# A change to a kernel

A Trainium2 kernel in Tile for eight cores. Each change is traced through the code before it is run; then its result is given, and at the end why.

## The inputs

From the reference program:

~~~python
kernel_name = 'mk_early_fusion_d1_tok_img1024_r4_37cdb2'
~~~

The reference program's inputs, by name, type and shape, before any split over the cores:

~~~text
x: bfloat16 [4, 5, 128, 128]
txt: bfloat16 [4, 512, 256]
L0_tok_W: bfloat16 [320, 256]
L0_tok_gamma: bfloat16 [256]
L0_attn_norm_w: bfloat16 [256]
L0_attn_Wq: bfloat16 [256, 1024]
L0_attn_Wkv: bfloat16 [256, 2048]
L0_attn_Wout: bfloat16 [1024, 256]
L0_attn_Wg: bfloat16 [256, 16]
L0_ffn_gate_w: bfloat16 [256, 8]
L0_ffn_w1: bfloat16 [8, 256, 1024]
L0_ffn_w2: bfloat16 [8, 1024, 256]
~~~

## The kernel

This version passes the check below. Parts that the changes do not touch are left out, as marked.

~~~python
from contextlib import ExitStack
import concourse.bass as bass
import concourse.tile as tile
from concourse import mybir
from concourse.libnrt import PhysicalAddress, logical_to_physical_core_id
from concourse.masks import make_identity
from concourse.replica_groups import get_dma_mask_from_physical
BF = mybir.dt.bfloat16
FH = mybir.dt.float16
F32 = mybir.dt.float32
ACTF = mybir.ActivationFunctionType
ALU = mybir.AluOpType
AX = mybir.AxisListType
PSUM = bass.MemoryType.PSUM
ORDERED = {mybir.EngineType.PE, mybir.EngineType.DVE, mybir.EngineType.Activation}
POOL = mybir.EngineType.Pool
SP = mybir.EngineType.SP
P = 128
NT = 6
NCORES = 8
SLOTS = 192
EPS = 1e-5
RMS_EPS = 1.1920928955078125e-07
CHUNKS = ((0, 2), (2, 4), (4, 6))
SHIFT, SAFE_MIN, SAFE_MAX = 18.0, 1e-30, 1e30
SCORE = 100.0
def input_shard_spec():
    b = ("core_a", "core_b")
    return {
        "x": (b, None, None, None),
        "txt": (b, None, None),
        "L0_attn_Wq": (None, "hbm"),
        "L0_attn_Wout": ("hbm", None),
        "L0_attn_Wg": (None, "hbm"),
        "L0_ffn_w1": ("hbm", None, None),
        "L0_ffn_w2": ("hbm", None, None),
    }
def on_act(e, j):
    return e % 2 == 0 if j >= NT - 2 else True
def rank_of(arm):
    return arm.logical % NCORES
def route(arm, rank):
    logical = arm.logical - arm.logical % NCORES + rank
    phys = logical_to_physical_core_id(logical, arm.node_id_4, trn_type="TRN2")
    pa = PhysicalAddress.from_phys(phys, node_id=arm.node_id_4)
    return pa.pnc, pa.rid, get_dma_mask_from_physical(int(arm) % 128, phys)
def kernel(tc: tile.TileContext, ins: dict, outs: list) -> None:
    with ExitStack() as est:
        Kernel(tc, ins, outs[0], est).run()
class Kernel:
    def __init__(self, tc, ins, out, est):
        self.tc, self.nc, self.ins, self.out, self.est = tc, tc.nc, ins, out, est
        self.cp = est.enter_context(tc.tile_pool(name="const", bufs=1))
        self.wp = est.enter_context(tc.tile_pool(name="work", bufs=3))
        self.groups = [list(range(NCORES))]
    def run(self):
        tc, cp = self.tc, self.cp
        self.recv = cp.tile([P, NT, 256], FH, name="recv")
        self.recv2 = cp.tile([P, NT, 256], FH, name="recv2")
        self.fin = cp.tile([P, 4, NT, 256], BF, name="fin")
        self.flags = cp.tile([P, NCORES, 16], F32, name="flags")
        self.nc.vector.memset(self.recv2[:].rearrange("p j c -> p (j c)").bitcast(F32), 0.0)
        shared = [self.recv[:], self.recv2[:], self.fin[:], self.flags[:]]
        self.true_max = False
        with tc.collective(replica_groups=self.groups, shared_outs=shared, sems=NT + 2 * len(CHUNKS) + 1) as cc:
            self.cc = cc
            self.loads()
# ... lines 68 to 72 left out
    def again(self):
        tc, nc, cp = self.tc, self.nc, self.cp
        self.true_max = True
        self.unlimit = cp.tile([P, 1], F32, name="unlimit")
        nc.vector.reciprocal(out=self.unlimit[:], in_=self.limit[:])
        nc.vector.tensor_scalar(out=self.unlimit[:], in0=self.unlimit[:], scalar1=0.125, scalar2=None, op0=ALU.mult)
        self.headsel = cp.tile([8, 8, P], BF, name="headsel")
        nc.gpsimd.memset(self.headsel[:], 1.0)
        nc.gpsimd.affine_select(
            out=self.headsel[:], in_=self.headsel[:], compare_op=ALU.is_equal, fill=0.0, base=0,
            pattern=[[-1, 8], [0, P]], channel_multiplier=1,
        )
        shared = [self.recv[:], self.recv2[:], self.fin[:]]
        with tc.collective(replica_groups=self.groups, shared_outs=shared, sems=NT + 2 * len(CHUNKS)) as cc:
            self.cc = cc
            self.layer()
    def layer(self):
        tc = self.tc
        with tc.tile_pool(name="ps_a", bufs=4, space=PSUM) as sp, tc.tile_pool(
            name="ps_m", bufs=2, space=PSUM
        ) as mp, tc.tile_pool(name="ps_g", bufs=2, space=PSUM) as gp, tc.tile_pool(name="pt", bufs=22) as ptp:
            self.sp, self.mp, self.gp, self.ptp = sp, mp, gp, ptp
            if not self.true_max:
                self.alloc()
            with tc.manual_schedule(engines=ORDERED):
                self.stages()
        with tc.tile_pool(name="ep", bufs=1, reuse_waits="tile") as ep:
            self.moe(ep)
    def stages(self):
        fast = not self.true_max
        groups = [(i, g) for i in range(NT) for g in range(i + 1)]
        slots = [[] for _ in range(len(groups) + 12)]
        for i in range(NT):
            first, last = i * (i + 1) // 2, i * (i + 1) // 2 + i
            for slot, step, args in (
                (first + (i + 2) // 2, self.values, (i, 0)),
                (last + 1, self.values, (i, 1)),
                (last + 3, self.turn_values, (i,)),
                (last + 4, self.project, (i,)),
                (last + 8, self.residual, (i,)),
                (last + 9, self.turn_residual, (i,)),
                (last + 10, self.gate, (i,)),
                (last + 11, self.keys, (i,)),
                (last + 13, self.turn_keys, (i,)),
                (last + 14, self.keep_keys, (i,)),
            ):
                if slot < len(groups):
                    slots[slot].append((step, args))
        self.blk = [{} for _ in range(NT)]
        self.kept = {}
        if fast:
            self.tokens()
        else:
            self.scores(*groups[0])
            self.scores(*groups[1])
        for n in range(len(groups)):
            if n + 2 < len(groups):
                self.scores(*groups[n + 2])
            for step, args in slots[n]:
                step(*args)
            if fast and n == 4:
                self.late_consts()
        l = NT - 1
        self.values(l, 1)
        self.turn_keys(l - 2)
        self.compare(0)
        self.turn_values(l)
        self.keep_keys(l - 2)
        self.residual(l - 1)
        self.compare(1)
        self.project(l)
        self.turn_residual(l - 1)
        self.count(0)
        self.gate(l - 1)
        self.compare(2)
        self.keys(l - 1)
        self.count(1)
        self.turn_keys(l - 1)
        self.compare(3)
        self.residual(l)
        self.keep_keys(l - 1)
        self.turn_residual(l)
        self.count(2)
        self.gate(l)
        self.count(3)
        self.compare(l - 1)
        self.keys(l)
        self.turn_keys(l)
        self.keep_keys(l)
        self.count(l - 1)
        self.compare(l)
        if fast:
            self.send_check()
        self.count(l)
        for i in range(NT):
            self.normal(i)
    def limiter(self):
        nc, cp, wp = self.nc, self.cp, self.wp
        ps = self.mp.tile([P, 2], F32, name="misc")
        nc.tensor.matmul(ps[:], lhsT=self.onesf[:], rhs=self.squares[:], start=True, stop=True)
        tot = wp.tile([P, 2], F32, name="tot")
        nc.vector.tensor_copy(out=tot[:], in_=ps[:])
        prod = wp.tile([P, 1], F32, name="prod")
        nc.vector.tensor_scalar(
            out=prod[:], in0=tot[:, 0:1], scalar1=tot[:, 1:2], scalar2=1e-30, op0=ALU.mult, op1=ALU.add
        )
        nc.gpsimd.tensor_tensor(out=prod[:], in0=prod[:], in1=self.mhalf[:, 0:1], op=ALU.pow)
        self.limit = cp.tile([P, 1], F32, name="limit")
        nc.vector.tensor_scalar(
            out=self.limit[:], in0=prod[:], scalar1=32.0 * SCORE, scalar2=1.0, op0=ALU.mult, op1=ALU.min
        )
    def send_check(self):
        nc, wp, cc = self.nc, self.wp, self.cc
        l = self.lall[:].rearrange("p i h -> p (i h)")
        ok = wp.tile([P, 2, NT * 8], F32, name="ok")
        nc.vector.tensor_scalar(out=ok[:, 0], in0=l, scalar1=SAFE_MIN, scalar2=None, op0=ALU.is_ge)
        nc.vector.scalar_tensor_tensor(
            out=ok[:, 1], in0=l, scalar=SAFE_MAX, in1=ok[:, 0], op0=ALU.is_le, op1=ALU.mult
        )
        mine = wp.tile([P, 16], F32, name="mine")
        nc.vector.memset(mine[:], 0.0)
        nc.vector.tensor_reduce(out=mine[:, 0:1], in_=ok[:, 1], axis=AX.X, op=ALU.min)
        nc.vector.scalar_tensor_tensor(
            out=mine[:, 0:1], in0=self.limit[:], scalar=1.0, in1=mine[:, 0:1], op0=ALU.is_ge, op1=ALU.mult
        )
        cc.remote_dma_broadcast_einops(
            self.flags[:], mine[:], remote_sem=cc.sems[NT + 2 * len(CHUNKS)], repeat="R p f -> S p R f"
        )
    def read_check(self, pool):
        nc, cp, wp, cc = self.nc, self.cp, self.wp, self.cc
        cc.wait_inc(cc.sems[NT + 2 * len(CHUNKS)], 16, acquire=[self.flags[:]])
        ok = wp.tile([P, 1], BF, name="okall")
        nc.vector.tensor_reduce(out=ok[:], in_=self.flags[:, :, 0], axis=AX.X, op=ALU.min)
        ps = pool.tile([1, 1], F32, name="pg")
        nc.tensor.matmul(ps[:], lhsT=ok[:], rhs=self.ones[:, 0:1], start=True, stop=True)
        self.flag = cp.tile([1, 1], mybir.dt.int32, name="flag")
        nc.vector.tensor_scalar(out=self.flag[:], in0=ps[:], scalar1=P - 0.5, scalar2=None, op0=ALU.is_lt)
    def minus_max(self, i):
        nc, wp, tok, nb = self.nc, self.wp, slice(i * P, (i + 1) * P), i + 1
        neg = wp.tile([P, 8], BF, name="neg")
        for h in range(8):
            m, r = h // 2, slice(64 * (h % 2), 64 * (h % 2) + 64)
            mx = wp.tile([P, 3], F32, name="rowmax")
            nc.vector.memset(mx[:], -3.0e38)
            for c in range(0, i, 4):
                n = min(4, i - c) * P
                ps = self.sp.tile([P, 512], F32, name="sps")
                nc.tensor.matmul(
                    ps[:, 0:n], lhsT=self.qT[r, m, tok], rhs=self.kT[r, m, c * P : c * P + n], start=True, stop=True
                )
                nc.vector.tensor_reduce(out=mx[:, c // 4 : c // 4 + 1], in_=ps[:, 0:n], axis=AX.X, op=ALU.max)
            ps = self.sp.tile([P, P], F32, name="sps")
            nc.tensor.matmul(ps[:], lhsT=self.qT[r, m, tok], rhs=self.kT[r, m, tok], start=True, stop=True)
            own = wp.tile([P, P], F32, name="diag")
            nc.vector.tensor_copy(out=own[:], in_=ps[:])
            nc.gpsimd.affine_select(
                out=own[:], in_=own[:], compare_op=ALU.is_ge, fill=-3.0e38, base=0, pattern=[[-1, P]],
                channel_multiplier=1,
            )
            nc.vector.tensor_reduce(out=mx[:, 2:3], in_=own[:], axis=AX.X, op=ALU.max)
            nc.vector.tensor_reduce(out=neg[:, h : h + 1], in_=mx[:], axis=AX.X, op=ALU.max, negate=True)
        ps = self.mp.tile([8, P], BF, name="misc")
        nc.tensor.transpose(ps[:], neg[:], self.identb[:])
        rows = wp.tile([8, P], BF, name="negT")
        nc.vector.tensor_copy(out=rows[:], in_=ps[:])
        return rows
    def loads(self):
        nc, ins, cp = self.nc, self.ins, self.cp
        x = ins["x"]
        self.x3 = x3 = cp.tile([40, 2048], BF, name="x3")
        def image(c, eng):
            eng.dma_start(
                out=x3[c * 8 : (c + 1) * 8, :].rearrange("p (i w) -> p i w", i=16),
                in_=x[0, c].rearrange("(i p) w -> p i w", p=8),
            )
        self.txt_sb = cp.tile([P, 4, 256], BF, name="txt_sb")
        nc.gpsimd.dma_start(out=self.txt_sb[:], in_=ins["txt"][0].rearrange("(j p) d -> p j d", p=P))
        self.tokw = cp.tile([40, 8, 256], BF, name="tokw")
        nw = cp.tile([P, 2], BF, name="nw")
        self.gamma = cp.tile([P, 256], BF, name="gamma")
        wq = cp.tile([P, 2, 512], BF, name="wq")
        wk = cp.tile([P, 2, 512], BF, name="wk")
        wv = cp.tile([P, 2, 512], BF, name="wv")
        wg = cp.tile([P, 2, 8], BF, name="wg")
# ... lines 257 to 270 left out
        self.warm = cp.tile([P, 1], F32, name="warm0")
        nc.vector.memset(self.warm[:], 0.0)
        self.nw, self.nwf = nw, cp.tile([P, 2], F32, name="nwf")
        self.raw = {"q": wq, "k": wk, "v": wv, "g": wg}
        self.w16 = {n: cp.tile([P, 2, 8 if n == "g" else 512], FH, name="w16" + n) for n in "qkvg"}
        self.squares = cp.tile([P, 2], F32, name="squares")
        self.wo = cp.tile([P, 4, 256], BF, name="wo")
        nc.sync.dma_start(out=self.wo[:], in_=ins["L0_attn_Wout"].rearrange("(k p) d -> p k d", p=P))
        self.gw = cp.tile([P, 2, 8], BF, name="gw")
# ... lines 280 to 282 left out
        self.w1 = cp.tile([P, 4, 2, 1024], BF, name="w1")
        self.w2 = cp.tile([P, 4, 8, 256], BF, name="w2")
# ... lines 285 to 287 left out
    def fold(self, name):
        nc = self.nc
        src, dst = self.raw[name], self.w16[name]
        for k in range(2):
            w = self.nwf[:, k : k + 1]
            if name in "qv":
                nc.scalar.activation(out=dst[:, k], in_=src[:, k], func=ACTF.Copy, scale=w)
            else:
                eng = nc.vector if name == "k" else nc.gpsimd
                eng.tensor_scalar(out=dst[:, k], in0=src[:, k], scalar1=w, scalar2=None, op0=ALU.mult)
    def square(self, name):
        sq, n = self.wp.tile([P, 2, 256], FH, name="sq"), "qk".index(name)
        self.nc.scalar.activation(
            out=sq[:], in_=self.w16[name][:, :, ::2], func=ACTF.Square, accum_out=self.squares[:, n : n + 1]
        )
    def consts(self):
        nc, cp = self.nc, self.cp
        self.mhalf = cp.tile([P, 4], F32, name="mhalf")
        nc.gpsimd.memset(self.mhalf[:], -0.5)
        self.onesf = cp.tile([P, P], F32, name="onesf")
        nc.gpsimd.memset(self.onesf[:], 1.0)
        self.ident = cp.tile([P, P], FH, name="ident")
        make_identity(nc, self.ident[:])
        self.vv = cp.tile([P, NT, 8, 65], FH, name="vv")
        nc.gpsimd.memset(self.vv[:, :, :, 64:65], 2.0)
        self.kk = cp.tile([P, NT, 2, 4, 32], FH, name="kk")
        nc.vector.memset(self.kk[:], 1.0)
        nc.gpsimd.memset(self.kk[:, :, 1, :, 2:4], -1.0)
        self.kT2 = cp.tile([P, 2, NT * P], FH, name="kT2")
        tie = cp.tile([P, 2, 4, 32], BF, name="tie")
        nc.gpsimd.memset(tie[:], 2.0**-16)
        pidx = cp.tile([P, 4], F32, name="pidx")
        nc.gpsimd.iota(pidx[:], [[0, 4]], base=0, channel_multiplier=1, allow_small_or_imprecise_dtypes=True)
        for n, sign in ((0, 1.0), (1, -1.0)):
            nc.gpsimd.tensor_scalar(
                out=tie[:, n, :, n], in0=pidx[:], scalar1=sign * 2.0**-16, scalar2=None, op0=ALU.mult
            )
        self.tie = tie
        self.tieT = cp.tile([P, 2, P], BF, name="tieT")
        self.mean256 = cp.tile([P, P], BF, name="mean256")
        nc.gpsimd.memset(self.mean256[:], 1.0 / 256)
        self.identb = cp.tile([P, P], BF, name="identb")
        make_identity(nc, self.identb[:])
        self.iota = cp.tile([P, SLOTS], BF, name="iota")
        nc.gpsimd.iota(
            self.iota[:], [[1, SLOTS]], base=0, channel_multiplier=0, allow_small_or_imprecise_dtypes=True
        )
        self.alpha = cp.tile([P, 2, 4], F32, name="alpha")
        self.beta = cp.tile([P, NT, 4], F32, name="beta")
        nc.gpsimd.memset(self.alpha[:], 0.5)
        nc.gpsimd.memset(self.alpha[:, 1, 1::2], 1.0)
        for j in range(NT):
            for e0 in range(2):
                later = sum(64 if on_act(e0, k) else 128 for k in range(j + 1, NT))
                nc.gpsimd.memset(self.beta[:, j, e0::2], (64.0 * (j + 1) if on_act(e0, j) else 0.0) - 1.0 + later)
        self.ones = cp.tile([P, 2], BF, name="ones")
        nc.gpsimd.memset(self.ones[:, 0:1], 1.0)
        nc.gpsimd.memset(self.ones[:, 1:2], 0.5)
    def norm_stats(self, srcs, name, bias, scale):
        nc, wp, n = self.nc, self.wp, len(srcs)
        mv = wp.tile([P, n, 2], F32, name=name + "_mv")
        st = wp.tile([P, n, 6], F32, name=name + "_st")
        for k, src in enumerate(srcs):
            nc.vector.bn_stats(out=st[:, k], in_=src)
        for k in range(n):
            nc.vector.bn_aggr(out=mv[:, k], in_=st[:, k])
        ve = wp.tile([P, n], F32, name=name + "_ve")
        nc.vector.tensor_scalar(out=ve[:], in0=mv[:, :, 1], scalar1=scale, scalar2=bias, op0=ALU.mult, op1=ALU.add)
        rs = wp.tile([P, n], F32, name=name + "_rs")
        nc.gpsimd.tensor_tensor(out=rs[:], in0=ve[:], in1=self.mhalf[:, 0:n], op=ALU.pow)
        return [(mv[:, k, 0:1], rs[:, k : k + 1]) for k in range(n)]
    def mean_var(self, src, name, mv=None):
        nc, wp = self.nc, self.wp
        st = wp.tile([P, 6], F32, name=name + "_st")
        nc.vector.bn_stats(out=st[:], in_=src)
        if mv is None:
            mv = wp.tile([P, 2], F32, name=name + "_mv")[:]
        nc.vector.bn_aggr(out=mv, in_=st[:])
        return mv
    def normalize(self, out, src, mean, rstd):
        self.nc.vector.tensor_scalar(
            out=out, in0=src, scalar1=mean, scalar2=rstd, op0=ALU.subtract, op1=ALU.mult
        )
    def transpose2(self, dst, src, pool, name):
        nc = self.nc
        tp = pool.tile([P, 2, P], FH, name=name)
        for k in range(2):
            nc.tensor.transpose(tp[:, k], src[:, k * P : (k + 1) * P], self.ident[:])
        nc.vector.tensor_copy(out=dst, in_=tp[:])
    def tokens(self):
        nc, cp = self.nc, self.cp
        h0i = cp.tile([P, 2, 256], F32, name="h0i")
# ... lines 380 to 382 left out
        for j in range(2):
            hp = self.sp.tile([P, 256], F32, name="sps")
# ... lines 385 to 421 left out
        for j, (mv, st) in enumerate(((mv0, st0), (mv1, st1))):
            nc.gpsimd.tensor_scalar(out=h0i[:, j], in0=mv[1][:], scalar1=st[2], scalar2=None, op0=ALU.mult)
    def late_consts(self):
        nc, cp = self.nc, self.cp
        gps = self.mp.tile([P, 8], F32, name="misc")
        for k in range(2):
            nc.tensor.matmul(gps[:], lhsT=self.mean256[:], rhs=self.gw[:, k], start=k == 0, stop=k == 1)
        self.gwc = cp.tile([P, 2, 8], FH, name="gwc")
        for k in range(2):
            nc.vector.tensor_tensor(out=self.gwc[:, k], in0=self.gw[:, k], in1=gps[:], op=ALU.subtract)
        tp = self.mp.tile([P, 2, P], BF, name="misc")
        for n in range(2):
            nc.tensor.transpose(tp[:, n], self.tie[:, n].rearrange("p e c -> p (e c)"), self.identb[:])
        nc.vector.tensor_copy(out=self.tieT[:], in_=tp[:])
    def image_mean(self, hp):
        nc, wp = self.nc, self.wp
        mv = self.mean_var(hp[:], "tok")
        u = wp.tile([P, 256], F32, name="u")
# ... lines 440 to 442 left out
        ve = wp.tile([P, 2], F32, name="tok_ve")
        nc.vector.tensor_scalar(out=ve[:, 0:1], in0=mv[:, 1:2], scalar1=EPS, scalar2=None, op0=ALU.add)
        t = wp.tile([P, 1], F32, name="tok_t")
# ... lines 446 to 449 left out
    def image_stats(self, t, u, ve):
        nc, wp = self.nc, self.wp
        mu = self.mean_var(u[:], "tokg")
        nc.vector.scalar_tensor_tensor(
            out=ve[:, 1:2], in0=mu[:, 1:2], scalar=1.0 + RMS_EPS, in1=t[:], op0=ALU.mult, op1=ALU.add
        )
        rs = wp.tile([P, 2], F32, name="tok_rs")
        nc.gpsimd.tensor_tensor(out=rs[:], in0=ve[:], in1=self.mhalf[:, 0:2], op=ALU.pow)
        return mu[:, 0:1], rs[:, 1:2], rs[:, 0:1]
    def centred(self, src, mean, rs):
        xn = self.wp.tile([P, 256], FH, name="xn", bufs=4)
        self.normalize(xn[:], src, mean, rs)
        return xn
    def turn(self, j, xn):
        self.transpose2(self.xT[:, :, j * P : (j + 1) * P], xn, self.mp, "misc")
    def alloc(self):
        cp = self.cp
        self.xT = cp.tile([P, 2, NT * P], FH, name="xT")
        self.qT = cp.tile([P, 4, NT * P], FH, name="qT")
        self.kT = cp.tile([P, 4, NT * P], FH, name="kT")
        self.gtanh = cp.tile([P, NT, 8], F32, name="gtanh")
        self.lall = cp.tile([P, NT, 8], F32, name="lall")
        self.own = cp.tile([P, NT, 256], FH, name="own")
        self.hn = cp.tile([P, NT, 256], FH, name="hn")
        self.h1 = cp.tile([P, NT, 256], FH, name="h1")
        self.rank = cp.tile([P, 4, NT], F32, name="rank")
    def qkv(self, i):
        nc, tok = self.nc, slice(i * P, (i + 1) * P)
        for name, dst in (("q", self.qT), ("k", self.kT)):
            ps = self.sp.tile([P, 4, P], F32, name="sps")
# ... lines 480 to 485 left out
            if name == "q":
                nc.scalar.mul(out=dst[:, :, tok], in_=ps[:], mul=self.limit[:])
            else:
                nc.vector.tensor_copy(out=dst[:, :, tok], in_=ps[:])
        ps = self.sp.tile([P, 512], F32, name="sps")
        for k in range(2):
            nc.tensor.matmul(ps[:], lhsT=self.xT[:, k, tok], rhs=self.w16["v"][:, k], start=k == 0, stop=k == 1)
        copy = nc.vector.tensor_copy if i < 2 else nc.scalar.copy
        copy(out=self.vv[:, i, :, 0:64], in_=ps[:].rearrange("p (h d) -> p h d", h=8))
        gp = self.mp.tile([P, 8], F32, name="misc")
        for k in range(2):
            nc.tensor.matmul(gp[:], lhsT=self.xT[:, k, tok], rhs=self.w16["g"][:, k], start=k == 0, stop=k == 1)
        nc.scalar.activation(out=self.gtanh[:, i], in_=gp[:], func=ACTF.Tanh, scale=0.5)
    def scores(self, i, g):
        nc, nb = self.nc, i + 1
        if g == 0:
            self.rows = self.minus_max(i) if self.true_max else None
        rows = self.rows
        shift, scale = (0.0, self.unlimit[:]) if self.true_max else (-SHIFT, 0.125)
        sps = [self.sp.tile([P, 4, P], F32, name="sps") for _ in range(2)]
        diag = []
        for s in range(4):
            m, j = divmod(4 * g + s, nb)
            if j == i:
                diag.append(s)
            for hh in range(2):
                r = slice(64 * hh, 64 * hh + 64)
                nc.tensor.matmul(
                    sps[hh][:, s], lhsT=self.kT[r, m, j * P : (j + 1) * P], rhs=self.qT[r, m, i * P : (i + 1) * P],
                    start=True, stop=rows is None,
                )
                if rows is not None:
                    nc.tensor.matmul(
                        sps[hh][:, s], lhsT=self.headsel[:, 2 * m + hh], rhs=rows[:], start=False, stop=True
                    )
        for hh in range(2):
            pt = self.ptp.tile([P, 4, P], BF, name="pt")
            nc.scalar.activation(out=pt[:], in_=sps[hh][:], func=ACTF.Exp, scale=scale, bias=shift)
            if diag:
                step = diag[1] - diag[0] if len(diag) > 1 else 1
                v = pt[:, diag[0] : diag[-1] + 1 : step]
                nc.gpsimd.affine_select(
                    out=v, in_=v, compare_op=ALU.is_ge, fill=0.0, base=0,
                    pattern=[[0, len(diag)], [1, P]], channel_multiplier=-1,
                )
            for s in range(4):
                m, j = divmod(4 * g + s, nb)
                self.blk[i][2 * m + hh, j] = pt[:, s]
    def values(self, i, half):
        nc, wp, blk, b0 = self.nc, self.wp, self.blk[i], 4 * half
        if half == 0:
            self.kept["osb", i] = wp.tile([P, 8, 64], FH, name="osb")
        osb = self.kept["osb", i]
        ops = self.mp.tile([P, 4, 65], F32, name="misc")
        for hh in range(4):
            for j in range(i + 1):
                nc.tensor.matmul(
                    ops[:, hh], lhsT=blk[b0 + hh, j], rhs=self.vv[:, j, b0 + hh], start=j == 0, stop=j == i
                )
        rl = wp.tile([P, 4], F32, name="rl")
        nc.vector.reciprocal(out=rl[:], in_=ops[:, :, 64])
        nc.vector.tensor_copy(out=self.lall[:, i, b0 : b0 + 4], in_=ops[:, :, 64])
        sc = wp.tile([P, 4], F32, name="sc")
        nc.vector.scalar_tensor_tensor(
            out=sc[:], in0=self.gtanh[:, i, b0 : b0 + 4], scalar=1.0, in1=rl[:], op0=ALU.add, op1=ALU.mult
        )
        nc.vector.tensor_tensor(
            out=osb[:, b0 : b0 + 4], in0=ops[:, :, 0:64], in1=sc[:].unsqueeze(2).broadcast_to([P, 4, 64]),
            op=ALU.mult,
        )
    def turn_values(self, i):
        nc = self.nc
        tps = self.mp.tile([P, 4, P], FH, name="misc")
        of = self.kept.pop(("osb", i))[:].rearrange("p h d -> p (h d)")
        for k in range(4):
            nc.tensor.transpose(tps[:, k], of[:, k * P : (k + 1) * P], self.ident[:])
        oT = self.kept["oT", i] = self.wp.tile([P, 4, P], FH, name="oT")
        nc.vector.tensor_copy(out=oT[:], in_=tps[:])
    def project(self, i):
        nc, cc, oT = self.nc, self.cc, self.kept.pop(("oT", i))
        wps = self.mp.tile([P, 256], F32, name="misc")
        for k in range(4):
            nc.tensor.matmul(wps[:], lhsT=oT[:, k], rhs=self.wo[:, k], start=k == 0, stop=k == 3)
        nc.vector.scalar_tensor_tensor(
            out=self.own[:, i], in0=self.h0[i], scalar=0.5, in1=wps[:], op0=ALU.mult, op1=ALU.add
        )
        for arm in self.tc.SwitchCoreId([POOL]):
            pid, rid, mask = route(arm, rank_of(arm) ^ 1)
            cc.remote_dma(
                self.recv[:, i], self.own[:, i], remote_sem=cc.sems[i], pid=pid, routing_id=rid, dma_engine_mask=mask
            )
    def residual(self, i):
        nc, wp, cc = self.nc, self.wp, self.cc
        cc.wait_inc(cc.sems[i], 16, acquire=[self.recv[:, i]])
        h1 = self.h1[:, i]
        nc.vector.tensor_tensor(out=h1, in0=self.own[:, i], in1=self.recv[:, i], op=ALU.add)
        mv = self.mean_var(h1, "ln2")
        ve = wp.tile([P, 1], F32, name="ln2_ve")
        nc.vector.tensor_scalar(out=ve[:], in0=mv[:, 1:2], scalar1=EPS, scalar2=None, op0=ALU.add)
        rs = wp.tile([P, 1], F32, name="ln2_rs")
        nc.gpsimd.tensor_tensor(out=rs[:], in0=ve[:], in1=self.mhalf[:, 0:1], op=ALU.pow)
        self.kept["ln2", i] = mv[:, 0:1], rs[:]
    def turn_residual(self, i):
        nc = self.nc
        tp = self.gp.tile([P, 2, P], FH, name="post")
        for k in range(2):
            nc.tensor.transpose(tp[:, k], self.h1[:, i, k * P : (k + 1) * P], self.ident[:])
        hT = self.kept["hT", i] = self.wp.tile([P, 2, P], FH, name="hT")
        nc.vector.tensor_copy(out=hT[:], in_=tp[:])
    def gate(self, i):
        nc, wp = self.nc, self.wp
        hT, rs = self.kept.pop(("hT", i)), self.kept["ln2", i][1]
        gp = self.gp.tile([P, 8], F32, name="post")
        for k in range(2):
            nc.tensor.matmul(gp[:], lhsT=hT[:, k], rhs=self.gwc[:, k], start=k == 0, stop=k == 1)
        mx = wp.tile([P, 1], F32, name="mx")
        nc.vector.tensor_reduce(out=mx[:], in_=gp[:], axis=AX.X, op=ALU.max, negate=True)
        nb = wp.tile([P, 1], F32, name="nb")
        nc.vector.tensor_tensor(out=nb[:], in0=mx[:], in1=rs, op=ALU.mult)
        ex = wp.tile([P, 8], F32, name="ex")
        se = wp.tile([P, 1], F32, name="se")
        nc.scalar.activation(out=ex[:], in_=gp[:], func=ACTF.Exp, scale=rs, bias=nb[:], accum_out=se[:])
        self.kept["ex", i] = ex, se
    def keys(self, i):
        nc, wp = self.nc, self.wp
        ex, se = self.kept.pop(("ex", i))
        rse = wp.tile([P, 1], F32, name="rse")
        nc.vector.reciprocal(out=rse[:], in_=se[:])
        flat = self.kk[:, i].rearrange("p n e c -> p (n e c)")
        hi, lo = (flat[:, c : c + 252].rearrange("p (n r) -> p n r", n=2)[:, :, 0:97:32] for c in (2, 3))
        full = wp.tile([P, 4], F32, name="full")
        for dst, src in ((hi, ex[:, 0:4].unsqueeze(1).broadcast_to([P, 2, 4])), (full[:], ex[:, 0:4])):
            nc.vector.tensor_scalar(
                out=dst, in0=src, scalar1=rse[:], scalar2=2.0**14, op0=ALU.mult, op1=ALU.mult
            )
        nc.vector.tensor_tensor(
            out=lo, in0=full[:].unsqueeze(1).broadcast_to([P, 2, 4]), in1=hi, op=ALU.subtract
        )
    def turn_keys(self, i):
        nc = self.nc
        tp = self.kept["keys", i] = self.gp.tile([P, 2, P], FH, name="post")
        for n in range(2):
            nc.tensor.transpose(tp[:, n], self.kk[:, i, n].rearrange("p e c -> p (e c)"), self.ident[:])
    def keep_keys(self, i):
        self.nc.vector.tensor_copy(
            out=self.kT2[:, :, i * P : (i + 1) * P], in_=self.kept.pop(("keys", i))[:]
        )
    def normal(self, i):
        mean, rs = self.kept.pop(("ln2", i))
        self.nc.gpsimd.tensor_scalar(
            out=self.hn[:, i], in0=self.h1[:, i], scalar1=mean, scalar2=rs, op0=ALU.subtract, op1=ALU.mult
        )
    def compare(self, j):
        nc, wp, n = self.nc, self.wp, (j + 1) * P
        pieces = [(c0, min(n, c0 + 512)) for c0 in range(0, n, 512)]
        racc = wp.tile([P, len(pieces), 4], F32, name=f"racc{len(pieces)}")
        G = [wp.tile([P, NT * P], BF, name="G", bufs=8) for _ in range(4)]
        self.kept["G", j] = racc, G
        for x, (c0, c1) in enumerate(pieces):
            for e in range(4):
                rows, trow = slice(32 * e, 32 * e + 4), slice(32 * e, 32 * e + 2)
                w, last = c1 - c0, c1 == n
                dps = self.sp.tile([P, 512], F32, name="sps")
                nc.tensor.matmul(
                    dps[:, 0:w], lhsT=self.kT2[rows, 0, j * P : (j + 1) * P], rhs=self.kT2[rows, 1, c0:c1],
                    start=True, stop=not last, tile_position=(32 * e, 0),
                )
                if last:
                    nc.tensor.matmul(
                        dps[:, w - P : w], lhsT=self.tieT[trow, 0], rhs=self.tieT[trow, 1], start=False, stop=True,
                        tile_position=(32 * e, 0),
                    )
                acc = racc[:, x, e : e + 1]
                if on_act(e, j):
                    nc.scalar.activation(
                        out=G[e][:, c0:c1], in_=dps[:, 0:w], func=ACTF.Sign, bias=2.0**-60, accum_out=acc
                    )
                else:
                    nc.vector.tensor_scalar(
                        out=G[e][:, c0:c1], in0=dps[:, 0:w], scalar1=0.0, scalar2=0.0, op0=ALU.is_ge, op1=ALU.add,
                        accum_out=acc,
                    )
    def count(self, j):
        nc, wp = self.nc, self.wp
        racc, G = self.kept.pop(("G", j))
        if j:
            cs = self.mp.tile([P, 4, NT], F32, name="misc")
            for e in range(4):
                k = 1 if on_act(e, j) else 0
                for i in range(j):
                    nc.tensor.matmul(
                        cs[:, e, i : i + 1], lhsT=G[e][:, i * P : (i + 1) * P], rhs=self.ones[:, k : k + 1],
                        start=True, stop=True,
                    )
        if j == NT - 1:
            warm = wp.tile([P, 4], F32, name="warm")
            nc.scalar.activation(out=warm[:], in_=racc[:, 1], func=ACTF.Gelu)
        row = racc[:, 0]
        if racc.shape[1] == 2:
            nc.vector.tensor_tensor(out=row, in0=row, in1=racc[:, 1], op=ALU.add)
        t2 = wp.tile([P, 4], F32, name="t2")
        nc.vector.tensor_tensor(out=t2[:], in0=row, in1=self.alpha[:, j // (NT - 2)], op=ALU.mult)
        nc.vector.tensor_tensor(out=self.rank[:, :, j], in0=t2[:], in1=self.beta[:, j], op=ALU.add)
        if j:
            r = self.rank[:, :, 0:j]
            nc.vector.tensor_tensor(out=r, in0=r, in1=cs[:, :, 0:j], op=ALU.subtract)
    def moe(self, ep):
        nc, tc, rank = self.nc, self.tc, self.rank
        oh = ep.tile([P, NT, 4, SLOTS], FH, name="oh")
        xin = ep.tile([P, 4, 2, SLOTS], FH, name="xin")
        hT = ep.tile([P, 4, 8, SLOTS], FH, name="hTe")
        ohT = ep.tile([P, 6, NT * P], FH, name="ohT")
        y = ep.tile([P, 6, 256], FH, name="y")
        psl = ep.tile([P, 6], F32, name="psl")
        facc = ep.tile([P, NT, 256], F32, name="facc")
        part = ep.tile([P, NT, 256], FH, name="part")
        res = ep.tile([P, NT, 256], BF, name="res")
        for e in range(4):
            for j in range(NT):
                nc.vector.tensor_scalar(
                    out=oh[:, j, e], in0=self.iota[:], scalar1=rank[:, e, j : j + 1], scalar2=None,
                    op0=ALU.is_equal,
                )
        with tc.tile_pool(name="ps_e", bufs=2, space=PSUM) as pp:
            for q in range(2):
                pair = a, b = (2 * q, 2 * q + 1)
                parts = [[(a, 0, 0, P)], [(a, P, 0, 64), (b, 0, 64, 64)], [(b, 64, 0, P)]]
                for e in pair:
                    ps = pp.tile([P, 2, SLOTS], F32, name="pg")
                    for cb in range(2):
                        for j in range(NT):
                            nc.tensor.matmul(
                                ps[:, cb], lhsT=self.hn[:, j, cb * P : (cb + 1) * P], rhs=oh[:, j, e],
                                start=j == 0, stop=j == NT - 1,
                            )
                    nc.vector.tensor_copy(out=xin[:, e], in_=ps[:])
                for e in pair:
                    for m in range(0, 8, 2):
                        ps = pp.tile([P, 2, SLOTS], F32, name="pu")
# ... lines 725 to 731 left out
                for c, segs in enumerate(parts):
                    c += 3 * q
                    tp = pp.tile([P, NT * P], FH, name="pt2", bufs=1)
# ... lines 735 to 738 left out
                    pps = pp.tile([P, 1], F32, name="pg")
# ... lines 740 to 745 left out
                    nc.vector.tensor_scalar(
                        out=psl[:, c : c + 1], in0=pps[:], scalar1=2.0**-14, scalar2=None, op0=ALU.mult
                    )
                for c, segs in enumerate(parts):
                    c += 3 * q
                    ps = pp.tile([P, 256], F32, name="py", bufs=1)
# ... lines 752 to 760 left out
                for j in range(NT):
                    ps = pp.tile([P, 256], F32, name="po")
# ... lines 763 to 779 left out
    def swap_halves(self, part, c):
        cc, js = self.cc, slice(*CHUNKS[c])
        for arm in self.tc.SwitchCoreId([POOL]):
            r = rank_of(arm)
            pid, rid, mask = route(arm, r ^ 1)
            theirs = slice(64, 128) if r % 2 == 0 else slice(0, 64)
            cc.remote_dma(
                self.recv2[theirs, js], part[theirs, js], remote_sem=cc.sems[NT + c], pid=pid, routing_id=rid,
                dma_engine_mask=mask,
            )
# ... lines 790 to 810 left out
~~~

## The check

Each version is built for the chip and then run in the instruction-level simulator with its race detector on. The run must end, and the outputs must be finite and agree with the reference within bounds. A version can fail by a data race, a semaphore race, a deadlock, NaN or inf, wrong values, a read of memory that it has not written, or a refusal by the build. The simulator fills memory that was never written with NaN and refuses most reads of bytes that still belong to an earlier tile. Tile gives a tile its slot at its first write; tiles of one tag take their slots in the order in which the code first writes them, while other ready work may be reordered; a deadlock over slots is found when the kernel is built.

## Change 1, to the kernel above

~~~diff
--- before.py
+++ after.py
@@ -36,7 +36,15 @@
         "L0_ffn_w2": ("hbm", None, None),
     }
 def on_act(e, j):
-    return e % 2 == 0 if j >= NT - 2 else True
+    return j < NT - 2 or (e != 3 if j == NT - 2 else e % 2 == 0)
+def in_turn(*steps):
+    steps = list(steps)
+    while steps:
+        for step in list(steps):
+            try:
+                next(step)
+            except StopIteration:
+                steps.remove(step)
 def rank_of(arm):
     return arm.logical % NCORES
 def route(arm, rank):
@@ -116,7 +124,7 @@
                 (last + 13, self.turn_keys, (i,)),
                 (last + 14, self.keep_keys, (i,)),
             ):
-                if slot < len(groups):
+                if slot < len(groups) - 1:
                     slots[slot].append((step, args))
         self.blk = [{} for _ in range(NT)]
         self.kept = {}
@@ -128,44 +136,31 @@
         for n in range(len(groups)):
             if n + 2 < len(groups):
                 self.scores(*groups[n + 2])
-            for step, args in slots[n]:
-                step(*args)
+            in_turn(*(step(*args) for step, args in slots[n]))
             if fast and n == 4:
                 self.late_consts()
         l = NT - 1
-        self.values(l, 1)
-        self.turn_keys(l - 2)
-        self.compare(0)
-        self.turn_values(l)
-        self.keep_keys(l - 2)
-        self.residual(l - 1)
-        self.compare(1)
-        self.project(l)
-        self.turn_residual(l - 1)
-        self.count(0)
-        self.gate(l - 1)
-        self.compare(2)
-        self.keys(l - 1)
-        self.count(1)
-        self.turn_keys(l - 1)
-        self.compare(3)
-        self.residual(l)
-        self.keep_keys(l - 1)
-        self.turn_residual(l)
-        self.count(2)
-        self.gate(l)
-        self.count(3)
-        self.compare(l - 1)
-        self.keys(l)
-        self.turn_keys(l)
-        self.keep_keys(l)
-        self.count(l - 1)
-        self.compare(l)
+        cmp = [self.compare(j) for j in range(NT)]
+        in_turn(self.values(l, 1), self.keys(l - 2))
+        in_turn(self.turn_keys(l - 2), cmp[0])
+        in_turn(self.turn_values(l), self.keep_keys(l - 2), self.residual(l - 1))
+        in_turn(self.project(l), self.turn_residual(l - 1), cmp[1])
+        in_turn(self.gate(l - 1), self.count(0))
+        in_turn(cmp[2], self.keys(l - 1))
+        in_turn(self.turn_keys(l - 1), self.count(1))
+        in_turn(self.keep_keys(l - 1), cmp[3])
+        in_turn(self.residual(l), self.count(2))
+        in_turn(self.turn_residual(l), *(self.normal(i) for i in range(l - 1)))
+        next(cmp[4])
+        in_turn(self.gate(l), self.count(3))
+        next(cmp[4])
+        in_turn(self.keys(l))
+        in_turn(self.turn_keys(l), cmp[4])
+        in_turn(self.keep_keys(l))
+        in_turn(cmp[5], self.count(l - 1), self.normal(l - 1))
         if fast:
             self.send_check()
-        self.count(l)
-        for i in range(NT):
-            self.normal(i)
+        in_turn(self.count(l), self.normal(l))
     def limiter(self):
         nc, cp, wp = self.nc, self.cp, self.wp
         ps = self.mp.tile([P, 2], F32, name="misc")
@@ -185,9 +180,9 @@
         nc, wp, cc = self.nc, self.wp, self.cc
         l = self.lall[:].rearrange("p i h -> p (i h)")
         ok = wp.tile([P, 2, NT * 8], F32, name="ok")
-        nc.vector.tensor_scalar(out=ok[:, 0], in0=l, scalar1=SAFE_MIN, scalar2=None, op0=ALU.is_ge)
+        nc.vector.tensor_scalar(out=ok[:, 0], in0=l, scalar1=1.0 / SAFE_MAX, scalar2=None, op0=ALU.is_ge)
         nc.vector.scalar_tensor_tensor(
-            out=ok[:, 1], in0=l, scalar=SAFE_MAX, in1=ok[:, 0], op0=ALU.is_le, op1=ALU.mult
+            out=ok[:, 1], in0=l, scalar=1.0 / SAFE_MIN, in1=ok[:, 0], op0=ALU.is_le, op1=ALU.mult
         )
         mine = wp.tile([P, 16], F32, name="mine")
         nc.vector.memset(mine[:], 0.0)
@@ -332,14 +327,26 @@
         nc.gpsimd.iota(
             self.iota[:], [[1, SLOTS]], base=0, channel_multiplier=0, allow_small_or_imprecise_dtypes=True
         )
-        self.alpha = cp.tile([P, 2, 4], F32, name="alpha")
+        self.alpha = cp.tile([P, NT, 4], F32, name="alpha")
         self.beta = cp.tile([P, NT, 4], F32, name="beta")
         nc.gpsimd.memset(self.alpha[:], 0.5)
-        nc.gpsimd.memset(self.alpha[:, 1, 1::2], 1.0)
         for j in range(NT):
-            for e0 in range(2):
-                later = sum(64 if on_act(e0, k) else 128 for k in range(j + 1, NT))
-                nc.gpsimd.memset(self.beta[:, j, e0::2], (64.0 * (j + 1) if on_act(e0, j) else 0.0) - 1.0 + later)
+            rows = [
+                (64.0 * (j + 1) if on_act(e, j) else 0.0) - 1.0
+                + sum(64 if on_act(e, k) else 128 for k in range(j + 1, NT))
+                for e in range(4)
+            ]
+            for e in range(4):
+                if not on_act(e, j):
+                    nc.gpsimd.memset(self.alpha[:, j, e : e + 1], 1.0)
+            for v in sorted(set(rows)):
+                where = [e for e in range(4) if rows[e] == v]
+                step = where[1] - where[0] if len(where) > 1 else 1
+                if where == list(range(where[0], where[-1] + 1, step)):
+                    nc.gpsimd.memset(self.beta[:, j, where[0] : where[-1] + 1 : step], v)
+                else:
+                    for e in where:
+                        nc.gpsimd.memset(self.beta[:, j, e : e + 1], v)
         self.ones = cp.tile([P, 2], BF, name="ones")
         nc.gpsimd.memset(self.ones[:, 0:1], 1.0)
         nc.gpsimd.memset(self.ones[:, 1:2], 0.5)
@@ -542,13 +549,15 @@
                 nc.tensor.matmul(
                     ops[:, hh], lhsT=blk[b0 + hh, j], rhs=self.vv[:, j, b0 + hh], start=j == 0, stop=j == i
                 )
-        rl = wp.tile([P, 4], F32, name="rl")
-        nc.vector.reciprocal(out=rl[:], in_=ops[:, :, 64])
-        nc.vector.tensor_copy(out=self.lall[:, i, b0 : b0 + 4], in_=ops[:, :, 64])
+        yield
+        rl = self.lall[:, i, b0 : b0 + 4]
+        nc.vector.reciprocal(out=rl, in_=ops[:, :, 64])
+        yield
         sc = wp.tile([P, 4], F32, name="sc")
         nc.vector.scalar_tensor_tensor(
-            out=sc[:], in0=self.gtanh[:, i, b0 : b0 + 4], scalar=1.0, in1=rl[:], op0=ALU.add, op1=ALU.mult
-        )
+            out=sc[:], in0=self.gtanh[:, i, b0 : b0 + 4], scalar=1.0, in1=rl, op0=ALU.add, op1=ALU.mult
+        )
+        yield
         nc.vector.tensor_tensor(
             out=osb[:, b0 : b0 + 4], in0=ops[:, :, 0:64], in1=sc[:].unsqueeze(2).broadcast_to([P, 4, 64]),
             op=ALU.mult,
@@ -559,6 +568,7 @@
         of = self.kept.pop(("osb", i))[:].rearrange("p h d -> p (h d)")
         for k in range(4):
             nc.tensor.transpose(tps[:, k], of[:, k * P : (k + 1) * P], self.ident[:])
+        yield
         oT = self.kept["oT", i] = self.wp.tile([P, 4, P], FH, name="oT")
         nc.vector.tensor_copy(out=oT[:], in_=tps[:])
     def project(self, i):
@@ -566,6 +576,7 @@
         wps = self.mp.tile([P, 256], F32, name="misc")
         for k in range(4):
             nc.tensor.matmul(wps[:], lhsT=oT[:, k], rhs=self.wo[:, k], start=k == 0, stop=k == 3)
+        yield
         nc.vector.scalar_tensor_tensor(
             out=self.own[:, i], in0=self.h0[i], scalar=0.5, in1=wps[:], op0=ALU.mult, op1=ALU.add
         )
@@ -579,10 +590,16 @@
         cc.wait_inc(cc.sems[i], 16, acquire=[self.recv[:, i]])
         h1 = self.h1[:, i]
         nc.vector.tensor_tensor(out=h1, in0=self.own[:, i], in1=self.recv[:, i], op=ALU.add)
-        mv = self.mean_var(h1, "ln2")
+        yield
+        st = wp.tile([P, 6], F32, name="ln2_st")
+        nc.vector.bn_stats(out=st[:], in_=h1)
+        yield
+        mv = wp.tile([P, 2], F32, name="ln2_mv", bufs=NT)
+        nc.vector.bn_aggr(out=mv[:], in_=st[:])
+        yield
         ve = wp.tile([P, 1], F32, name="ln2_ve")
         nc.vector.tensor_scalar(out=ve[:], in0=mv[:, 1:2], scalar1=EPS, scalar2=None, op0=ALU.add)
-        rs = wp.tile([P, 1], F32, name="ln2_rs")
+        rs = wp.tile([P, 1], F32, name="ln2_rs", bufs=NT)
         nc.gpsimd.tensor_tensor(out=rs[:], in0=ve[:], in1=self.mhalf[:, 0:1], op=ALU.pow)
         self.kept["ln2", i] = mv[:, 0:1], rs[:]
     def turn_residual(self, i):
@@ -590,6 +607,7 @@
         tp = self.gp.tile([P, 2, P], FH, name="post")
         for k in range(2):
             nc.tensor.transpose(tp[:, k], self.h1[:, i, k * P : (k + 1) * P], self.ident[:])
+        yield
         hT = self.kept["hT", i] = self.wp.tile([P, 2, P], FH, name="hT")
         nc.vector.tensor_copy(out=hT[:], in_=tp[:])
     def gate(self, i):
@@ -598,8 +616,10 @@
         gp = self.gp.tile([P, 8], F32, name="post")
         for k in range(2):
             nc.tensor.matmul(gp[:], lhsT=hT[:, k], rhs=self.gwc[:, k], start=k == 0, stop=k == 1)
+        yield
         mx = wp.tile([P, 1], F32, name="mx")
         nc.vector.tensor_reduce(out=mx[:], in_=gp[:], axis=AX.X, op=ALU.max, negate=True)
+        yield
         nb = wp.tile([P, 1], F32, name="nb")
         nc.vector.tensor_tensor(out=nb[:], in0=mx[:], in1=rs, op=ALU.mult)
         ex = wp.tile([P, 8], F32, name="ex")
@@ -611,6 +631,7 @@
         ex, se = self.kept.pop(("ex", i))
         rse = wp.tile([P, 1], F32, name="rse")
         nc.vector.reciprocal(out=rse[:], in_=se[:])
+        yield
         flat = self.kk[:, i].rearrange("p n e c -> p (n e c)")
         hi, lo = (flat[:, c : c + 252].rearrange("p (n r) -> p n r", n=2)[:, :, 0:97:32] for c in (2, 3))
         full = wp.tile([P, 4], F32, name="full")
@@ -618,6 +639,7 @@
             nc.vector.tensor_scalar(
                 out=dst, in0=src, scalar1=rse[:], scalar2=2.0**14, op0=ALU.mult, op1=ALU.mult
             )
+        yield
         nc.vector.tensor_tensor(
             out=lo, in0=full[:].unsqueeze(1).broadcast_to([P, 2, 4]), in1=hi, op=ALU.subtract
         )
@@ -626,23 +648,24 @@
         tp = self.kept["keys", i] = self.gp.tile([P, 2, P], FH, name="post")
         for n in range(2):
             nc.tensor.transpose(tp[:, n], self.kk[:, i, n].rearrange("p e c -> p (e c)"), self.ident[:])
+        yield
     def keep_keys(self, i):
         self.nc.vector.tensor_copy(
             out=self.kT2[:, :, i * P : (i + 1) * P], in_=self.kept.pop(("keys", i))[:]
         )
+        yield
     def normal(self, i):
         mean, rs = self.kept.pop(("ln2", i))
-        self.nc.gpsimd.tensor_scalar(
-            out=self.hn[:, i], in0=self.h1[:, i], scalar1=mean, scalar2=rs, op0=ALU.subtract, op1=ALU.mult
-        )
+        self.normalize(self.hn[:, i], self.h1[:, i], mean, rs)
+        yield
     def compare(self, j):
         nc, wp, n = self.nc, self.wp, (j + 1) * P
         pieces = [(c0, min(n, c0 + 512)) for c0 in range(0, n, 512)]
         racc = wp.tile([P, len(pieces), 4], F32, name=f"racc{len(pieces)}")
         G = [wp.tile([P, NT * P], BF, name="G", bufs=8) for _ in range(4)]
         self.kept["G", j] = racc, G
-        for x, (c0, c1) in enumerate(pieces):
-            for e in range(4):
+        for e in range(4):
+            for x, (c0, c1) in enumerate(pieces):
                 rows, trow = slice(32 * e, 32 * e + 4), slice(32 * e, 32 * e + 2)
                 w, last = c1 - c0, c1 == n
                 dps = self.sp.tile([P, 512], F32, name="sps")
@@ -665,6 +688,7 @@
                         out=G[e][:, c0:c1], in0=dps[:, 0:w], scalar1=0.0, scalar2=0.0, op0=ALU.is_ge, op1=ALU.add,
                         accum_out=acc,
                     )
+            yield
     def count(self, j):
         nc, wp = self.nc, self.wp
         racc, G = self.kept.pop(("G", j))
@@ -680,12 +704,15 @@
         if j == NT - 1:
             warm = wp.tile([P, 4], F32, name="warm")
             nc.scalar.activation(out=warm[:], in_=racc[:, 1], func=ACTF.Gelu)
+        yield
         row = racc[:, 0]
         if racc.shape[1] == 2:
             nc.vector.tensor_tensor(out=row, in0=row, in1=racc[:, 1], op=ALU.add)
         t2 = wp.tile([P, 4], F32, name="t2")
-        nc.vector.tensor_tensor(out=t2[:], in0=row, in1=self.alpha[:, j // (NT - 2)], op=ALU.mult)
+        nc.vector.tensor_tensor(out=t2[:], in0=row, in1=self.alpha[:, j], op=ALU.mult)
+        yield
         nc.vector.tensor_tensor(out=self.rank[:, :, j], in0=t2[:], in1=self.beta[:, j], op=ALU.add)
+        yield
         if j:
             r = self.rank[:, :, 0:j]
             nc.vector.tensor_tensor(out=r, in0=r, in1=cs[:, :, 0:j], op=ALU.subtract)
~~~

### Trace

1. The diff, hunk by hunk.
 - `on_act`: block 4 puts e=3 off ACT; block 5 stays e=1,3 off. New `in_turn` round-robins generators.
 - `stages`: slot bound drops to `len(groups) - 1`; the tail is rewritten with generators.
 - `send_check`: bounds become `1.0 / SAFE_MAX` and `1.0 / SAFE_MIN`.
 - `consts`: `alpha` grows to [P, 6, 4]; `beta` is filled per distinct value.
 - `values`: tag `rl` goes; the reciprocal lands in `lall`; yields.
 - `turn_values`, `project`, `turn_residual`, `gate`, `keys`, `turn_keys`, `keep_keys`: yields (tags `misc`, `post`).
 - `residual`: `mean_var` inlined; `ln2_mv` and `ln2_rs` get `bufs=NT`.
 - `normal`: Pool to DVE. `compare`: e outside, pieces inside. `count`: `alpha[:, j]`, yields.

2. Is any step lost or left as an unrun generator? There are 21 groups, so slots 0..19 are now kept. The step at slot 20 must be found: i=3 has last=9, so `keys` is at 20; i=2 (last=5) ends with `keep_keys` at 19; i=4 (last=14) has `project` at 18 and `residual` at 22; i=5 (first=15) has `values(5,0)` at 18 and `values(5,1)` at 21. Only `keys(3)` falls out, and `in_turn(self.values(l, 1), self.keys(l - 2))` supplies it. All ten scheduled steps contain a `yield`, so each is a generator; every tail call goes through `in_turn` or `next`. Nothing is dropped.

3. Does interleaving within one slot break an order? Slot 1 holds `values(0,0)` and `values(0,1)`: the first trip of half 0 creates `osb` before half 1 reads `self.kept["osb", i]`. Slot 13 holds `turn_keys(0)`, `keys(1)`, `residual(2)`, `project(3)`, `values(4,0)`: different i, no shared data. Slot 18: `turn_keys(2)`, `turn_residual(3)`, `project(4)`, `values(5,0)`. Each i's own steps stay in separate slots except the pair in slot 1. The orders hold.

4. Can a pool tag starve, given that PE, DVE and ACT follow the code order? `misc` has 2 buffers: slots 1, 3, 5, 6, 8, 13 and 18 each hold two `misc` users, never three, and each reads its tile before its generator ends. `scores` and `late_consts` run between `in_turn` calls. `post` has 2: slot 15 has `turn_keys(1)` and `gate(2)`; slot 18 has `turn_keys(2)` and `turn_residual(3)`; slot 19 traces `keep_keys(2)` before the matmul of `gate(3)`, so the oldest tile's reader precedes the new writer. In the tail: `turn_keys(3)`, then `keep_keys(3)`, `turn_residual(4)`, `gate(4)`, `turn_keys(4)`, `keep_keys(4)`, `turn_residual(5)`, `gate(5)`, `turn_keys(5)`; at most two live. Every last reader precedes the write that needs its slot.

5. PSUM totals stay 4 + 2 + 2 = 8 banks. In `compare`, each (e, piece) takes its own `sps` tile, so two row tiles never share a live bank; the Trainium skill's PSUM page gives that hazard, writes of different row tiles into one bank. The tie matmul uses the same `tile_position=(32 * e, 0)` as its group's first matmul. A reused bank has had its ACT or DVE reader in between.

6. `G` has 8 buffers, four per `compare`. A generator's body does not run at `[self.compare(j) for j in range(NT)]`, so tiles are made at the first `next`. cmp[0] and cmp[1] fill 8; `count(0)` precedes cmp[2], which reuses block 0's four. `count(1)` precedes cmp[3]. `count(2)` precedes `next(cmp[4])`; `count(3)` comes between its two `next` calls, and reads block 3's tiles, not the ones cmp[4] takes. cmp[5] reuses block 3's four after `count(3)`. `racc1` and `racc2` have 3 buffers and at most two live. No cycle.

7. Does each `compare` find its keys? cmp[3] runs in `in_turn(self.keep_keys(l - 1), cmp[3])`, and `keep_keys(3)` is five lines earlier. cmp[4] starts after `keep_keys(4)`; cmp[5] after `in_turn(self.keep_keys(l))`. cmp[4] gives e=0 and e=1 by `next`, then e=2, 3 beside `turn_keys(5)`, before `count(l - 1)` reads all four. In `in_turn(cmp[5], self.count(l - 1), ...)` the count touches only block 4's `G` and `racc`. `count(l)` follows cmp[5]'s end, so the Gelu warm reads a full `racc[:, 1]`.

8. The rank constants. Sign rows need alpha 0.5 and +64(j+1); is_ge rows need alpha 1 and 0; each later block adds 64 or 128 against `ones` 0.5 or 1. For j=0 later sums are e0 and e2: 5·64=320; e1: 384; e3: 448. For j=4: 383, 447, 383, 127. For j=5: 383, -1, 383, -1. `where` is [0, 2] or [1, 3] with step 2, slices 0:3:2 and 1:4:2, or a single e; all 24 columns get written. Alpha is 1.0 at (4,3), (5,1), (5,3), exactly where `on_act` is false. `count` picks its `ones` column by the same `on_act`. The sums agree.

9. Is the safety check inverted? `lall` now holds 1/s. s ≤ 1e30 becomes ≥ `1.0 / SAFE_MAX`, and s ≥ 1e-30 becomes ≤ 1e30. Same set up to rounding. `lall` is fully written by `values(5,1)` before `send_check`, and `sc` reads the same slice under the alias `rl`, after the reciprocal on DVE; the dependence through SBUF is tracked by tile.

10. Would `normal` on ordered DVE now deadlock over ln2 tiles? All of `residual(0..5)` come before `normal(0)`: `residual(l)` is in the line before `turn_residual(l)`. Six mean and six rs tiles are live at once, against `bufs=NT` = 6. `ln2_ve` and `ln2_st` die inside `residual`. `gate(4)` and `gate(5)` read `kept["ln2", i]` before `normal(4)` and `normal(5)` pop it. `tensor_scalar` with two F32 [P,1] scalars meets the Vector page's rule of one dtype for both. `hn` is complete before `moe`.

11. Semaphores and remote traffic. `wait_inc(cc.sems[i], 16, ...)` still runs once per i in the generator's first trip. `residual(4)` waits for the peer's `project(4)` of slot 18; `residual(5)` comes after the local `project(5)`, so both peers send before they wait. `own[:, i]` is written before the remote DMA is issued in the same trip. No new increment exists.

12. Removed and hidden places. `rl` had no other printed reader. Space grows by `alpha` +64 bytes and a few tiny ln2 buffers, less `rl`. Parts of `tokens`, `run` and `moe` are left out, and no printed line there calls a changed generator as a plain function. The true-max layer reruns the same `stages`; `minus_max` is called from `scores`, outside any interleave.

13. No fault stands. The riskiest change is `normal` on ordered DVE with six ln2 tiles alive, closed by `bufs=NT` on both tags; next is the rank table, closed by step 8. The forecast is a pass.

Verdict before the run: it passes the check (chance of passing: 88 in 100).

### Result

The version passed the check.

## Why change 1 passed

A near version deadlocked:

~~~text
concourse.bass_interp.DeadlockException: Deadlock detected!
Tile ln2_mv_3248 (needed by I-3249, InstBNStatsAggregate from kernel.py::598) is waiting for a slot of tag 'ln2_mv' (without tag= or offset=, a tile's tag is its name) of pool 'work' (bufs=3); all of that tag's slots are held by ln2_mv_1880, ln2_mv_2477, ln2_mv_3115.
If the tiles on a line above must be live at the same time, raise bufs= for their tag or give some of them another tag.
Core 0, ins I-3251, InstTensorScalarPtr from kernel.py::601 deadlocked waiting for instruction I-3249, InstBNStatsAggregate from kernel.py::598 to complete in instruction I-3251
[cut]
~~~

From that version to this one:

~~~diff
--- before.py
+++ after.py
@@ -595,10 +595,10 @@
         nc.vector.bn_stats(out=st[:], in_=h1)
         yield
-        mv = wp.tile([P, 2], F32, name="ln2_mv")
+        mv = wp.tile([P, 2], F32, name="ln2_mv", bufs=NT)
         nc.vector.bn_aggr(out=mv[:], in_=st[:])
         yield
         ve = wp.tile([P, 1], F32, name="ln2_ve")
         nc.vector.tensor_scalar(out=ve[:], in0=mv[:, 1:2], scalar1=EPS, scalar2=None, op0=ALU.add)
-        rs = wp.tile([P, 1], F32, name="ln2_rs")
+        rs = wp.tile([P, 1], F32, name="ln2_rs", bufs=NT)
         nc.gpsimd.tensor_tensor(out=rs[:], in0=ve[:], in1=self.mhalf[:, 0:1], op=ALU.pow)
         self.kept["ln2", i] = mv[:, 0:1], rs[:]
~~~

The riskiest place is the lifetime of the `ln2` statistics. `residual(i)` stores `mv[:, 0:1], rs[:]` in `self.kept["ln2", i]`, and only `normal(i)` reads the mean and drops the pair.

After the change `normal` calls `self.normalize(...)`, a DVE instruction. DVE is in `ORDERED`, so it follows the written order, in which all six `residual` calls precede `normal(0)`. Six `ln2_mv` and six `ln2_rs` tiles are therefore live together. `bufs=NT` gives each tag six slots.

The near version kept the pool's three. Its message shows `ln2_mv_3248`, needed by I-3249 (`InstBNStatsAggregate`), waiting while three older `ln2_mv` tiles hold every slot. The fourth tile is likely that of `residual(3)`. The freeing reads stand later on the same ordered engine, so the wait never ends. The rule comes from the message ("must be live at the same time, raise bufs=") and from the code's order.

`ln2_rs` has the same lifetime; the message names only `ln2_mv`, so a failure on `ln2_rs` alone is not run. In the earlier passing kernel three slots sufficed likely because `normal` ran on Pool, which is outside `ORDERED` and could be scheduled earlier.

On a chip. No chip run of this version is shown, and a pass in the simulator leaves that open.

The trace in hindsight. Step 10 decided it: six means and six rstd values are live against `bufs=NT`, with every `residual` before `normal(0)`. The near version lacked that `bufs=NT` on both tags. The recounts of the slots, the `misc` pairs, the `G` reuse and the alpha and beta values agree with the code. 

The result settles, for the simulator, the doubts about generator order and the rank constants. Step 12 noted left-out parts of `tokens`, `run` and `moe`; the verdict did not rest on them.

To carry over. When a tile's last reader moves from an unordered engine to one inside `manual_schedule(engines=ORDERED)`, count how many tiles of its tag are first written before the first such reader in written order, and compare that with `bufs`.
